# A change to a kernel

A Trainium2 kernel in raw Bass. Each change is traced through the code before it is run; then its result is given, and at the end why.

## The inputs

The reference program's inputs, by name, type and shape:

~~~text
L0_attn_hidden_states: float32 [4, 1024, 128]
L0_attn_W_in: float32 [512, 128]
L0_attn_W_out: float32 [128, 256]
L0_attn_conv_w_fwd: float32 [256, 4]
L0_attn_conv_b_fwd: float32 [256]
L0_attn_Wx_fwd: float32 [96, 256]
L0_attn_Wdt_fwd: float32 [256, 64]
L0_attn_bdt_fwd: float32 [256]
L0_attn_A_log_fwd: float32 [256, 16]
L0_attn_D_fwd: float32 [256]
L0_attn_conv_w_rev: float32 [256, 4]
L0_attn_conv_b_rev: float32 [256]
L0_attn_Wx_rev: float32 [96, 256]
L0_attn_Wdt_rev: float32 [256, 64]
L0_attn_bdt_rev: float32 [256]
L0_attn_A_log_rev: float32 [256, 16]
L0_attn_D_rev: float32 [256]
L0_ffn_weight: float32 [128, 128]
L0_ffn_ln_gamma: float32 [128]
L0_ffn_ln_beta: float32 [128]
~~~

## The kernel

This version passes the check below. Parts that the changes do not touch are left out, as marked.

~~~python
import concourse.bass as bass
from concourse import mybir
from contextlib import ExitStack
BATCH, SEQ, MODEL = 4, 1024, 128
INNER, STATES, TAPS, RANK = 256, 16, 4, 64
P = 128
DT = INNER // P
CHUNK = 512
CHUNKS = SEQ // CHUNK
TT = CHUNK // P
TILES = BATCH * SEQ // P
FWD, REV = 0, 1
# ... lines 13 to 26 stand in the diff
POOL_C = ((2, 6, 10, 14),) * NG
NPC = sum(len(states) for states in POOL_C)
NVC = NG * STATES - NPC
C_RING, C_BANKS = 4, 2
LN1_EPS, LN2_EPS, QUANT_EPS, QB = 1e-5, 1e-3, 1e-5, 128.0
# ... lines 32 to 37 left out
def build(nc, h, w_in, w_out, conv_w_f, conv_b_f, wx_f, wdt_f, bdt_f, alog_f, d_f,
# ... lines 39 to 46 left out
    with ExitStack() as ctx:
        def sb(name, shape, dt=f32):
            return ctx.enter_context(nc.sbuf_tensor(name, shape, dt))
# ... lines 50 to 53 left out
        ident = sb("ident", [P, P])
        select = sb("select", [P, STATES, P], bf16)
        w_in_t = sb("w_in_t", [P, 2 * INNER])
        w_mix_t = sb("w_mix_t", [P, 4, P])
# ... lines 58 to 63 stand in the diff
        d_col = sb("d_col", [P, 2, DT])
        neg_a = sb("neg_a", [P, 2, DT, STATES])
        gamma_col = sb("gamma_col", [P, 1])
        beta_col = sb("beta_col", [P, 1])
# ... lines 68 to 72 left out
        PAD = TAPS - 1
        x_pad = sb("x_pad", [P, DT, PAD + SEQ + PAD])
        silu_z = sb("silu_z", [P, DT, SEQ])
        xs = sb("xs", [P, 2, DT, CHUNK])
# ... lines 77 to 79 left out
        x_dbl = sb("x_dbl", [P, CHUNK])
# ... lines 81 to 90 left out
        hs = sb("hs", [P, RING, DT, CHUNK])
        ch = sb("ch", [P, RING, DT, CHUNK])
        carry = sb("carry", [P, DT, STATES])
# ... lines 94 to 106 left out
        tiny = sb("tiny", [P, 16])
# ... lines 108 to 116 left out
        bc_rows = nc.dram_tensor("bc_rows", (NG, 2 * STATES, CHUNK), f32).ap()
        y_ps = pb("y_ps", [P, DT, CHUNK])
        da_ps = pb("da_ps", [P, DA_BANKS, CHUNK])
        c_ps = pb("c_ps", [P, 2, CHUNK])
# ... lines 121 to 127 stand in the diff
         rstd1_ready, x1_ready, x1_kept, mv2_ready, rstd2_ready, xn_ready, xn_ps, xn_sb, max_ready, all_max,
         w_sum, w_sum_all, wq_ready, bias_last_ready, clipped, out_ps, z_ready, mv_last_ready,
# ... lines 130 to 136 stand in the diff
             "rstd1_ready x1_ready x1_kept mv2_ready rstd2_ready xn_ready xn_ps xn_sb max_ready all_max "
             "w_sum w_sum_all wq_ready bias_last_ready clipped out_ps z_ready mv_last_ready "
             "rstd_last_ready final_ready stored").split()]
        b_in = [sem(f"b_in{k}") for k in range(RING)]
        c_in = [sem(f"c_in{k}") for k in range(C_RING)]
        block = ctx.enter_context(nc.Block())
        def following(b, s):
            return (b, s + 1) if s + 1 < NG else (b + 1, 0)
# ... lines 145 to 176 left out
        def last_column(s):
            return CHUNK - 1 if GROUPS[s][0] == FWD else 0
        @block.sync
        def _(sp):
# ... lines 181 to 186 left out
            def load_conv(g, loaded):
                cw, cb = directions[g][:2]
                sp.dma_start(conv_w[:, g], cw.rearrange("(a p) k -> p a k", p=P)).then_inc(loaded, 16)
                per_channel(conv_b[:, g], cb).then_inc(loaded, 16)
# ... lines 191 to 249 left out
        def _(pool):
# ... lines 251 to 256 left out
            nc.gpsimd.memset(x_pad[:, :, PAD + SEQ:], 0.0).then_inc(pads_ready, 1)
            nc.gpsimd.memset(bc_parts[:], 0.0).then_inc(pads_ready, 1)
            nc.gpsimd.memset(above_one[:], 1.0 + 2.0 ** -23).then_inc(pads_ready, 1)
            nc.gpsimd.memset(minus_three_quarters[:], -0.75).then_inc(pads_ready, 1)
            nc.gpsimd.memset(half[:], -0.5).then_inc(half_ready, 1)
            def times_b(b, s, n):
# ... lines 263 to 265 left out
                pool.wait_ge(b_in[n % RING], 16 * (STATES // RING * group + n // RING + 1))
                if not (isinstance(group, int) and group == 0 and n < RING):
                    pool.wait_ge(scanned, DT * (STATES * group + n - RING + 1))
                nc.gpsimd.tensor_tensor(dbx[:, n % RING], dtx[:, s % 2],
                                        b_ring[:, n % RING, :].unsqueeze(1).to_broadcast([P, DT, CHUNK]),
                                        ALU.mult).then_inc(dbx_ready, 1)
            def times_c(b, s, n):
                group = NG * b + s
                pool.wait_ge(scanned, DT * (STATES * group + n + 1))
                slot = pool_c(0, s, n) % C_RING
                pool.wait_ge(c_in[slot], 16 * (NPC // C_RING * b + pool_c(0, s, n) // C_RING + 1))
                if not (isinstance(group, int) and group == 0 and n < RING):
                    pool.wait_ge(summed, STATES * group + n - RING + 1)
                nc.gpsimd.tensor_tensor(ch[:, n % RING], hs[:, n % RING],
                                        c_ring[:, slot, :].unsqueeze(1).to_broadcast([P, DT, CHUNK]),
                                        ALU.mult).then_inc(ch_pool, 1)
# ... lines 282 to 284 left out
            def batch(b, first, last):
                for s in range(NG):
                    for n in range(STATES):
                        if first and s == 1 and n == 0:
                            pool.wait_ge(w_sum, 1)
                            nc.gpsimd.partition_all_reduce(tiny[:, 1:2], tiny[:, 0:1], P, REDUCE.add).then_inc(w_sum_all, 1)
# ... lines 291 to 308 left out
            pool.wait_ge(max_ready, 2 * BATCH + 1)
            nc.gpsimd.partition_all_reduce(tiny[:, 5:6], tiny[:, 4:5], P, REDUCE.max).then_inc(all_max, 1)
# ... lines 311 to 316 left out
        def _(act):
            nc.scalar.preload_act_table_set(SILU)
            def copy_ht(b, c):
                act.wait_ge(ht_ps, CHUNKS * b + c + 1)
                bank = c_ps[:, c, :] if isinstance(b, int) and b == 0 else pre[:]
                nc.scalar.copy(h_t[:, c * CHUNK:(c + 1) * CHUNK], bank).then_inc(ht_sb, 1)
# ... lines 323 to 329 stand in the diff
            def copy_z(b, j):
                a, c = divmod(j, CHUNKS)
                if j == 0 and not (isinstance(b, int) and b == 0):
                    act.wait_ge(g_ready, CHUNKS * b)
                act.wait_ge(z_ps, DT * CHUNKS * b + j + 1)
                nc.scalar.copy(silu_z[:, a, c * CHUNK:(c + 1) * CHUNK], pre[:]).then_inc(z_raw, 1)
            def prepare(b, s, stage):
                q = NG * b + s
                g, c = GROUPS[s]
                par = s % 2
                zero = isinstance(q, int) and q == 0
                if stage == "tap0":
                    act.wait_ge(x_sb, DT * (CHUNKS * b + (1 if s == 0 else CHUNKS)))
                    if zero:
                        act.wait_ge(pads_ready, 5)
# ... lines 345 to 356 stand in the diff
                    if not zero:
                        act.wait_ge(u_ps, 2 * q)
                        act.wait_ge(bc_rest_ready, q)
                        act.wait_ge(rows_stored, 16 * q)
                    nc.scalar.copy(x_dbl[:], pre[:]).then_inc(x_dbl_sb, 1)
                    if not (isinstance(q, int) and q < 2):
                        act.wait_ge(c_ps_ready, vector_c(b, s - 1) if s else vector_c(b - 1, NG - 1))
                    nc.scalar.copy(bc_parts[0:64, par], pre[0:64, :]).then_inc(bc_hi, 1)
                if stage == "middle":
                    act.wait_ge(bc_rest_ready, q + 1)
                    nc.scalar.copy(bc_parts[32:64, par], bc_rest[32:64, :]).then_inc(bc_mid, 1)
                if stage in ("take u0", "take u1"):
# ... lines 369 to 373 left out
                    nc.scalar.activation(sp_e[:, a], u, ACT.Abs, bias=bdt[:, g, a:a + 1]).then_inc(u_taken, 1)
                    nc.scalar.activation(sp_r[:, a], u, ACT.Relu, bias=bdt[:, g, a:a + 1]).then_inc(u_taken, 1)
                if stage == "exp":
                    act.wait_ge(u_taken, 4 * (q + 1))
                    nc.scalar.activation(sp_e[:], sp_e[:], ACT.Exp, scale=-1.0).then_inc(sp_e_ready, 1)
                if stage == "square":
                    act.wait_ge(sp_e_ready, q + 1)
                    nc.scalar.activation(sp_s[:], sp_e[:], ACT.Square, bias=minus_three_quarters[:]).then_inc(sp_square, 1)
                if stage == "ln":
                    nc.scalar.activation(sp_l[:], sp_e[:], ACT.Ln, bias=above_one[:]).then_inc(sp_l_ready, 1)
            def silu_of_z(b, c):
# ... lines 385 to 390 stand in the diff
                tile = (SEQ // P) * b_e + (1 - h_e) * TT
                dst = x1[:, tile:tile + TT, :] if isinstance(tile, int) else x1[:, bass.ds(tile, TT), :]
                nc.scalar.copy(dst, xn[:]).then_inc(x1_kept, 1)
            def norm_out(b_e, h_e):
                e = 2 * b_e + h_e
                act.wait_ge(xn_ps, e + 1)
                col = (SEQ * b_e + (1 - h_e) * CHUNK)
                dst = xn_t[:, col:col + CHUNK] if isinstance(col, int) else xn_t[:, bass.ds(col, CHUNK)]
                nc.scalar.activation(dst, pre[:], ACT.Identity,
                                     scale=gamma_col[:], bias=beta_col[:]).then_inc(xn_sb, 1)
            def batch(b, first, last):
                for s in range(NG):
# ... lines 403 to 406 left out
                    for n in range(STATES):
                        if n == 0:
                            act.wait_ge(dt_ready, group + 1)
                        for half in (DT * n, DT * n + 1):
                            state, a = divmod(half, DT)
                            if half >= DA_BANKS:
                                act.wait_ge(scanned, DT * STATES * group + half - DA_BANKS + 1)
                            elif not (first and s == 0):
                                same_bank = max(k for k in range(DT * STATES) if k % DA_BANKS == half)
# ... lines 416 to 421 stand in the diff
                        for j in range(DT * CHUNKS):
                            if n == TAKE_PROJECTIONS[f"tz{j}"] and s == j // 2:
                                copy_z(b, j)
                        if s == 1 and not last:
                            for c in range(CHUNKS):
                                if n == TAKE_PROJECTIONS[f"th{c}"]:
                                    copy_ht(b + 1, c)
                        if s == 2 and not last:
                            for j in range(DT * CHUNKS):
                                if n == TAKE_PROJECTIONS[f"tp{j}"]:
                                    copy_x(b + 1, j)
                        if s == NG - 1 or (s == 0 and not first):
                            of, h_e = (b, 0) if s else (b - 1, 1)
                            if n == CLOSING["keep"]:
# ... lines 436 to 441 stand in the diff
                                silu_of_z(b, 2 - s)
                            nc.scalar.preload_act_table_set(EXP_LN)
            copy_ht(0, 0)
            copy_x(0, 0)
# ... lines 446 to 451 stand in the diff
            copy_x(0, 2)
            copy_x(0, 3)
            prepare(0, 1, "tap0")
            act.wait_ge(dt_cols_in, 16 * 6)
# ... lines 456 to 461 stand in the diff
            act.wait_ge(cols_in, 16 * 5)
            batches(act, batch)
            keep_x1(BATCH - 1, 1)
            norm_out(BATCH - 1, 1)
            per = TILES // BATCH
            for c in range(BATCH):
                act.wait_ge(bias_last_ready, c + 1)
                for m in range(per * c, per * (c + 1)):
                    ins = nc.scalar.activation(z_last[:, m, :], z_last[:, m, :], ACT.Identity,
                                               scale=rstd_last[:, m:m + 1], bias=bias_last[:, m:m + 1])
                ins.then_inc(final_ready, 1)
        @block.vector
        def _(dve):
            small = [0]
            def chained(ins):
                small[0] += 1
                ins.then_inc(small_dve, 1)
                dve.wait_ge(small_dve, small[0])
            dve.wait_ge(ident_ready, 1)
            chained(nc.vector.tensor_tensor(xn[:, 0, 0:32], ident[:, 0:32], ident[:, 32:64], ALU.add))
            chained(nc.vector.tensor_tensor(xn[:, 0, 0:32], xn[:, 0, 0:32], ident[:, 64:96], ALU.add))
            nc.vector.tensor_copy(select[:], xn[:, 0, STATES:2 * STATES].unsqueeze(2).to_broadcast([P, STATES, P])
# ... lines 484 to 489 stand in the diff
                nc.vector.tensor_copy(wdt_t[:].rearrange("p g a m -> p (g a m)"), da_ps[:, 2, :]).then_inc(weights_sb, 1)
                nc.vector.tensor_copy(wx_rev_t[:].rearrange("p a m -> p (a m)"), pre[:, 0:DT * P]).then_inc(weights_sb, 1)
            def constants():
                dve.wait_ge(a_exp, 1)
                nc.vector.tensor_scalar(neg_a[:], neg_a[:], -1.0, None, ALU.mult).then_inc(a_ready, 1)
                for g in range(2):
                    for a in range(DT):
                        nc.vector.tensor_scalar(diag_d[:, g, a, :], ident[:], d_col[:, g, a:a + 1], None,
                                                ALU.mult).then_inc(diag_ready, 1)
            def quantise_weight():
# ... lines 500 to 502 left out
                chained(nc.vector.reciprocal(tiny[:, 3:4], tiny[:, 3:4]))
                chained(nc.vector.tensor_scalar(w_q[:], w_raw[:], tiny[:, 3:4], ROUND, ALU.mult, ALU.add))
                chained(nc.vector.tensor_scalar(w_q[:], w_q[:], ROUND, 1.0, ALU.subtract, ALU.min))
                nc.vector.tensor_scalar(w_q[:], w_q[:], -1.0, None, ALU.max).then_inc(wq_ready, 1)
            def prepare(b, s, stage):
                q = NG * b + s
                g, c = GROUPS[s]
# ... lines 510 to 524 stand in the diff
                    nc.vector.tensor_tensor(bc_rest[:], x_dbl[0:64, :], bc_parts[0:64, par],
                                            ALU.subtract).then_inc(bc_rest_ready, 1)
                if stage == "third":
                    dve.wait_ge(bc_mid, q + 1)
                    nc.vector.tensor_tensor(bc_parts[64:96, par], bc_rest[32:64, :], bc_parts[32:64, par],
                                            ALU.subtract).then_inc(bc_ready, 1)
                if stage == "series":
                    dve.wait_ge(sp_square, q + 1)
                    nc.vector.scalar_tensor_tensor(sp_s[:], sp_s[:], 39.0 / 16.0, sp_e[:],
                                                   ALU.add, ALU.mult).then_inc(sp_cube, 1)
                if stage == "min":
                    dve.wait_ge(sp_cube, q + 1)
                    dve.wait_ge(sp_l_ready, q + 1)
                    nc.vector.scalar_tensor_tensor(sp_s[:], sp_l[:], 3.0, sp_s[:],
                                                   ALU.mult, ALU.min).then_inc(sp_min, 1)
                if stage == "dt":
                    dve.wait_ge(sp_min, q + 1)
                    if not (isinstance(q, int) and q < 2):
                        dve.wait_ge(da_ready, DT * STATES * (q - 1))
                    nc.vector.scalar_tensor_tensor(dt[:, par], sp_s[:], 1.0 / 3.0, sp_r[:],
                                                   ALU.mult, ALU.add).then_inc(dt_ready, 1)
                if stage == "dtx":
                    dve.wait_ge(dt_ready, q + 1)
                    dve.wait_ge(xs_ready, q + 1)
                    if not (isinstance(q, int) and q < 2):
                        dve.wait_ge(dbx_ready, STATES * (q - 1))
                    nc.vector.tensor_tensor(dtx[:, par], dt[:, par], xs[:, par], ALU.mult).then_inc(dtx_ready, 1)
            def times_c(b, s, n):
                group = NG * b + s
                dve.wait_ge(c_ps_ready, vector_c(b, s, n) + 1)
                dve.wait_ge(scanned, DT * (STATES * group + n + 1))
                if not (isinstance(group, int) and group == 0 and n < RING):
                    dve.wait_ge(summed, STATES * group + n - RING + 1)
# ... lines 558 to 567 stand in the diff
                dve.wait_ge(silu_z_ready, e + 1)
                if not (isinstance(e, int) and e == 0):
                    dve.wait_ge(o_ps, e)
                nc.vector.tensor_tensor(gated[:], y_ps[:], silu_z[:, :, chunk_of(s)], ALU.mult).then_inc(g_ready, 1)
# ... lines 572 to 576 left out
            def aggregate(mv, mv_ready):
                for j in range(TT):
                    ins = nc.vector.bn_aggr(mv[:, j, :], stats[:, j, :])
                ins.then_inc(mv_ready, 1)
            def add_eps(e, mv, mv_ready, eps):
                dve.wait_ge(mv_ready, 2 * e + 1)
                nc.vector.tensor_scalar(mv[:, :, 1], mv[:, :, 1], eps, None, ALU.add).then_inc(mv_ready, 1)
            def norm_first(b, h_e, n):
                e = 2 * b + h_e
                tile0 = (1 - h_e) * TT
                if n == CLOSING["residual"]:
                    dve.wait_ge(h_res_ready, 16 * (b + 1))
                    dve.wait_ge(o_ps, e + 1)
                    nc.vector.tensor_tensor(resid[:], pre[:].rearrange("p (t m) -> p t m", t=TT),
                                            h_res[:, tile0:tile0 + TT, :], ALU.add).then_inc(resid_ready, 1)
                if n == CLOSING["mean1"]:
                    aggregate(mv1, mv1_ready)
                if n == CLOSING["scale1"]:
                    dve.wait_ge(rstd1_ready, e + 1)
                    for j in range(TT):
                        nc.vector.tensor_scalar(xn[:, j, :], resid[:, j, :], mv1[:, j, 0:1], rstd1[:, j:j + 1],
                                                ALU.subtract, ALU.mult).then_inc(x1_ready, 1)
                if n == CLOSING["mean2"]:
                    aggregate(mv2, mv2_ready)
                if n == CLOSING["scale2"]:
                    dve.wait_ge(x1_kept, e + 1)
                    dve.wait_ge(rstd2_ready, e + 1)
                    for j in range(TT):
                        nc.vector.tensor_scalar(xn[:, j, :], xn[:, j, :], mv2[:, j, 0:1], rstd2[:, j:j + 1],
                                                ALU.subtract, ALU.mult).then_inc(xn_ready, 1)
            def norm_second(b, h_e, n):
                e = 2 * b + h_e
                if n == CLOSING["residual"]:
                    dve.wait_ge(resid_ready, e + 1)
# ... lines 611 to 618 left out
            def largest(b, h_e):
                e = 2 * b + h_e
                dve.wait_ge(xn_sb, e + 1)
# ... lines 622 to 625 left out
            def batch(b, first, last):
                for s in range(NG):
# ... lines 628 to 630 left out
                    for n in range(STATES):
# ... lines 632 to 637 left out
                        for a in range(DT):
                            idx = STATES * group + n
                            dve.wait_ge(da_ready, DT * idx + a + 1)
                            if a == 0:
                                dve.wait_ge(dbx_ready, idx + 1)
                                if n >= RING:
                                    wait_c_product(dve, b, s, n - RING)
# ... lines 645 to 657 stand in the diff
                                                         in_scan_order(dbx[:, n % RING, a, :], s),
                                                         initial, ALU.mult, ALU.add).then_inc(scanned, 1)
                        if s == NG - 1:
                            norm_first(b, 0, n)
                        if s == 0 and not first:
                            norm_first(b - 1, 1, n)
                        if n:
                            prev = (b, s, n - 1)
# ... lines 666 to 673 stand in the diff
                            gate(b, 2)
                        if n == CLOSING["gate"] and s == 0 and not first:
                            gate(b - 1, 3)
                        if s == NG - 1:
                            norm_second(b, 0, n)
                        if s == 0 and not first:
# ... lines 680 to 690 left out
            prepare(0, 1, "tap1")
            prepare(0, 0, "rest")
            prepare(0, 1, "tap2")
            prepare(0, 0, "third")
            prepare(0, 1, "tap3")
            for stage in ("series", "min", "dt", "dtx"):
# ... lines 697 to 702 stand in the diff
            gate(BATCH - 1, 3)
            for n in range(STATES):
                for layer in range(2):
                    if n == CLOSING[f"mean{layer + 1}"]:
                        statistics_wait(2 * BATCH - 1, layer)
                norm_first(BATCH - 1, 1, n)
                norm_second(BATCH - 1, 1, n)
            largest(BATCH - 1, 1)
            gamma, inverse, scale_in, scale_out, scale, limit, minus_limit = (tiny[:, k:k + 1] for k in range(5, 12))
            dve.wait_ge(max_ready, 2 * BATCH)
            nc.vector.tensor_reduce(tiny[:, 4:5], part_max[:], X, ALU.max).then_inc(max_ready, 1)
            dve.wait_ge(all_max, 1)
# ... lines 715 to 732 stand in the diff
                for i in range(2):
                    j = 2 * c + i
                    dve.wait_ge(out_ps, j + 1)
                    t = slice(j * TT, (j + 1) * TT)
                    nc.vector.scalar_tensor_tensor(z_last[:, t, :].rearrange("p t m -> p (t m)"), last_bank(j),
                                                   scale, x1[:, t, :].rearrange("p t m -> p (t m)"),
                                                   ALU.mult, ALU.add).then_inc(z_ready, 1)
# ... lines 740 to 744 left out
                dve.wait_ge(stats_ready, 2 * TT * 2 * BATCH + per * (c + 1))
                for m in range(per):
                    ins = nc.vector.bn_aggr(mv_last[:, t0 + m, :], stats_last[:, t0 + m, :])
                ins.then_inc(mv_last_ready, 1)
                dve.wait_ge(mv_last_ready, 2 * c + 1)
                nc.vector.tensor_scalar(mv_last[:, t0:t0 + per, 1], mv_last[:, t0:t0 + per, 1], LN1_EPS, None,
                                        ALU.add).then_inc(mv_last_ready, 1)
            def last_bias(c):
                t = slice(c * per, (c + 1) * per)
                dve.wait_ge(rstd_last_ready, c + 1)
                nc.vector.scalar_tensor_tensor(bias_last[:, t], mv_last[:, t, 0], -1.0, rstd_last[:, t],
                                               ALU.mult, ALU.mult).then_inc(bias_last_ready, 1)
# ... lines 757 to 762 left out
        def _(pe):
            pe.wait_ge(ident_ready, 1)
            def transpose_w_in():
                pe.wait_ge(w_in_in, 16)
                for q in range(4):
                    ins = nc.tensor.transpose(y_ps[:, 0, q * P:(q + 1) * P], w_in_raw[:, q, :], ident[:])
                ins.then_inc(weights_ps, 1)
            def transpose_weights():
                pe.wait_ge(weights_in, 16 * 9)
                pe.wait_ge(raw_zero, 1)
                for a in range(DT):
                    nc.tensor.transpose(y_ps[:, 1, a * P:(a + 1) * P], w_out_raw[:, a * P:(a + 1) * P], ident[:])
                    ins = nc.tensor.transpose(y_ps[:, 1, (2 + a) * P:(3 + a) * P], wx_raw[:, 0, a * P:(a + 1) * P], ident[:])
                ins.then_inc(weights_ps, 1)
                for g in range(2):
                    for a in range(DT):
# ... lines 779 to 784 stand in the diff
            def wx_half(g, a):
                return w_mix_t[:, 2 + a, :] if g == FWD else wx_rev_t[:, a, :]
            def transpose_h(b, c):
                if c == 0:
                    pe.wait_ge(h_in_ready, 16 * (b + 1))
                    if not (isinstance(b, int) and b == 0):
                        pe.wait_ge(z_raw, DT * CHUNKS * b)
                elif not (isinstance(b, int) and b == 0):
                    pe.wait_ge(ht_sb, CHUNKS * b + c)
                bank = c_ps[:, c, :] if isinstance(b, int) and b == 0 else pre[:]
                for t in range(TT):
                    ins = nc.tensor.transpose(bank[:, t * P:(t + 1) * P], h_in[:, c * TT + t, :], ident[:])
                ins.then_inc(ht_ps, 1)
            def project_x(b, j):
                c, a = divmod(j, DT)
                bank = pre[:]
                if isinstance(b, int) and b == 0:
                    pe.wait_ge(ht_sb, c + 1)
                    bank = first_x_bank(j)
                elif j == 0:
                    pe.wait_ge(ht_sb, CHUNKS * (b + 1))
                    pe.wait_ge(u_taken, 4 * NG * b)
                else:
                    pe.wait_ge(x_sb, DT * CHUNKS * b + j)
                nc.tensor.matmul(bank, w_in_t[:, a * P:(a + 1) * P], h_t[:, c * CHUNK:(c + 1) * CHUNK],
                                 start=True, stop=True).then_inc(x_ps, 1)
            def project_z(b, j, first=False):
                a, c = divmod(j, CHUNKS)
                if j == 0 and first:
                    pe.wait_ge(u_taken, 4 * 2)
                elif j == 0:
                    pe.wait_ge(resid_ready, CHUNKS * b)
                elif j == 2:
                    pe.wait_ge(u_taken, 4 * (NG * b + 3))
                else:
# ... lines 820 to 829 stand in the diff
            def make_u(b, s, a):
                q = NG * b + s
                bank = pre[:]
                if a == 0:
                    pe.wait_ge(x_dbl_sb, q + 1)
                    pe.wait_ge(bc_hi, q + 1)
                elif isinstance(q, int) and q == 0:
                    bank = first_x_bank(3)
                else:
                    pe.wait_ge(u_taken, 4 * q + 2)
                nc.tensor.matmul(bank, wdt_t[:, GROUPS[s][0], a, :], x_dbl[:], start=True, stop=True).then_inc(u_ps, 1)
            def broadcast_c(b, s, n):
                group, k = NG * b + s, vector_c(0, s, n)
                if n == 0:
                    pe.wait_ge(bc_ready, group + 1)
# ... lines 845 to 848 left out
            def add_state(b, s, n):
                wait_c_product(pe, b, s, n)
                for a in range(DT):
                    ins = nc.tensor.matmul(y_ps[:, a, :], ident[:], ch[:, n % RING, a, :], start=False,
                                           stop=n == STATES - 1 and s != 1)
                ins.then_inc(summed, 1)
            def start_sum(b, s, first):
# ... lines 856 to 859 left out
                elif s == 0:
                    pe.wait_ge(g_ready, CHUNKS * b)
                elif s == 1:
                    pe.wait_ge(y_saved, b + 1)
                elif s == 3:
                    pe.wait_ge(g_ready, CHUNKS * b + 1)
# ... lines 866 to 869 left out
            def output_product(b, h_e, last):
                e = 2 * b + h_e
                pe.wait_ge(g_ready, e + 1)
                if h_e == 0 and last:
                    pe.wait_ge(u_taken, 4 * NG * BATCH)
                elif h_e == 0:
                    pe.wait_ge(u_taken, 4 * (NG * (b + 1) + 1))
                elif last:
                    pe.wait_ge(xn_sb, e)
                else:
                    pe.wait_ge(u_taken, 4 * (NG * (b + 1) + 2))
                for t in range(TT):
                    for a in range(DT):
                        ins = nc.tensor.matmul(pre[:, t * P:(t + 1) * P], gated[:, a, t * P:(t + 1) * P],
                                               w_mix_t[:, a, :], start=a == 0, stop=a == DT - 1)
                ins.then_inc(o_ps, 1)
# ... lines 886 to 902 stand in the diff
                            broadcast_c(b, s, n)
                        if not (last and s == NG - 1):
# ... lines 905 to 910 stand in the diff
                                output_product(of, h_e, last and s == NG - 1)
                            if n == CLOSING["transpose"]:
                                transpose_norm(of, h_e)
                        for j in range(DT * CHUNKS):
                            if n == PROJECTIONS[f"z{j}"] and s == j // 2:
                                project_z(b, j, first)
                        if s == 1 and not last:
                            for c in range(CHUNKS):
                                if n == PROJECTIONS[f"h{c}"]:
                                    transpose_h(b + 1, c)
                        if s == 2 and not last:
                            for j in range(DT * CHUNKS):
# ... lines 923 to 929 stand in the diff
                            add_state(b - 1, NG - 1, n - 2 + STATES)
                        if n == CLOSING["start sum"]:
                            start_sum(b, s, first)
                        for m in ADDED_AT[n]:
                            add_state(b, s, m)
            transpose_h(0, 0)
            transpose_h(0, 1)
            transpose_w_in()
# ... lines 938 to 943 stand in the diff
            pe.wait_ge(weights_sb, 4)
            pe.wait_ge(select_ready, 1)
            make_x_dbl(0, 0, (weights_sb, 4))
            make_u(0, 0, 0)
# ... lines 948 to 954 stand in the diff
            output_product(BATCH - 1, 1, True)
            transpose_norm(BATCH - 1, 1)
            pe.wait_ge(wq_ready, 1)
            pe.wait_ge(xn_sb, 2 * BATCH)
            for j in range(2 * BATCH):
                pe.wait_ge(clipped, j + 1)
                bank = last_bank(j)
                for t in range(TT):
                    k = (j * TT + t) * P
                    ins = nc.tensor.matmul(bank[:, t * P:(t + 1) * P], xn_t[:, k:k + P], w_q[:], start=True, stop=True)
                ins.then_inc(out_ps, 1)
# ... lines 966 to 983 left out
~~~

## The check

Each version is built for the chip and then run in the instruction-level simulator with its race detector on. The run must end, and the outputs must be finite and agree with the reference within bounds. A version can fail by a data race, a semaphore race, a deadlock, NaN or inf, wrong values, a read of memory that it has not written, or a refusal by the build. The simulator fills memory that was never written with NaN and refuses most reads of bytes that still belong to an earlier tile.

## Change 1, to the kernel above

~~~diff
--- before.py
+++ after.py
@@ -13,14 +13,15 @@
 GROUPS = ((FWD, 0), (FWD, 1), (REV, 1), (REV, 0))
 NG = len(GROUPS)
 RING = 4
-FIRST_STAGES = {"tap0": 10, "tap1": 10, "tap2": 11, "tap3": 12, "silu": 14, "x_dbl": 14}
+FIRST_STAGES = {"tap0": 10,  "tap1": 10, "tap2": 11, "tap3": 12, "silu": 14, "x_dbl": 14}
 LATER_STAGES = {"copy x_dbl": 0, "rest": 0, "u0": 0, "u1": 2, "take u0": 2, "middle": 3, "third": 3,
                 "take u1": 4, "exp": 5, "square": 6, "series": 6, "ln": 7, "min": 7, "dt": 8, "dtx": 9}
-PROJECTIONS = {"z0": 6, "z1": 8, "z2": 4, "z3": 6, "h0": 8, "h1": 10, "p0": 4, "p1": 6, "p2": 8, "p3": 10}
-TAKE_PROJECTIONS = {"tz0": 8, "tz1": 10, "tz2": 6, "tz3": 8, "th0": 10, "th1": 12, "tp0": 6, "tp1": 8, "tp2": 10, "tp3": 12}
-CLOSING = {"save": 3, "start sum": 3, "gate": 2, "output": 4, "residual": 5, "mean1": 6, "deviation1": 7,
+CONVOLVE = (10, 12, 12, 10)
+PROJECTIONS = {"z0": 6, "z1": 8, "z2": 4, "z3": 7, "h0": 8, "h1": 10, "p0": 4, "p1": 6, "p2": 8, "p3": 9}
+TAKE_PROJECTIONS = {"tz0": 7, "tz1": 10, "tz2": 6, "tz3": 8, "th0": 10, "th1": 12, "tp0": 6, "tp1": 8, "tp2": 10, "tp3": 12}
+CLOSING = {"save": 3, "start sum": 3, "gate": 1, "output": 4, "residual": 5, "mean1": 6, "deviation1": 7,
            "scale1": 8, "mean2": 9, "deviation2": 10, "keep": 10, "scale2": 11, "transpose": 12,
-           "affine": 14, "largest": 15}
+           "affine": 14, "largest": 14}
 ADDED_AT = ((), (), ()) + ((0,), (1, 2)) + tuple((n - 2,) for n in range(5, STATES))
 DA_BANKS = 3
 ROWS_AT = 12
@@ -58,6 +59,7 @@
         wx_rev_t = sb("wx_rev_t", [P, DT, P])
         wdt_t = sb("wdt_t", [P, 2, DT, P])
         diag_d = sb("diag_d", [P, 2, DT, P])
+        diag_conv = sb("diag_conv", [P, 2, TAPS, P])
         conv_w = sb("conv_w", [P, 2, DT, TAPS])
         conv_b = sb("conv_b", [P, 2, DT])
         bdt = sb("bdt", [P, 2, DT])
@@ -121,7 +123,7 @@
         pre = pb("pre", [P, CHUNK])
         (w_in_in, conv_in, weights_in, dt_cols_in, cols_in, ident_zero, ident_ready, pads_ready, raw_zero, half_ready, small_dve, select_ready, weights_ps,
          weights_sb, a_exp, a_ready, diag_ready, h_in_ready, h_res_ready, ht_ps, ht_sb, x_ps, x_sb, z_ps,
-         z_raw, silu_z_ready, tap0, conv, xs_ready, x_dbl_ps, x_dbl_sb, bc_hi, bc_rest_ready, bc_mid, bc_ready,
+         z_raw, silu_z_ready, diag_conv_ready, conv_ps, conv_sb, tap0, conv, xs_ready, x_dbl_ps, x_dbl_sb, bc_hi, bc_rest_ready, bc_mid, bc_ready,
          u_ps, u_taken, sp_e_ready, sp_l_ready, sp_square, sp_cube, sp_min, dt_ready, dtx_ready,
          rows_stored, dbx_ready, da_ready, scanned, carried, c_ps_ready, ch_vector,
          ch_pool, summed, y_saved, g_ready, o_ps, resid_ready, stats_ready, mv1_ready,
@@ -130,7 +132,7 @@
          rstd_last_ready, final_ready, stored) = [sem(n) for n in (
              "w_in_in conv_in weights_in dt_cols_in cols_in ident_zero ident_ready pads_ready raw_zero half_ready small_dve select_ready weights_ps "
              "weights_sb a_exp a_ready diag_ready h_in_ready h_res_ready ht_ps ht_sb x_ps x_sb z_ps "
-             "z_raw silu_z_ready tap0 conv xs_ready x_dbl_ps x_dbl_sb bc_hi bc_rest_ready bc_mid bc_ready "
+             "z_raw silu_z_ready diag_conv_ready conv_ps conv_sb tap0 conv xs_ready x_dbl_ps x_dbl_sb bc_hi bc_rest_ready bc_mid bc_ready "
              "u_ps u_taken sp_e_ready sp_l_ready sp_square sp_cube sp_min dt_ready dtx_ready "
              "rows_stored dbx_ready da_ready scanned carried c_ps_ready ch_vector "
              "ch_pool summed y_saved g_ready o_ps resid_ready stats_ready mv1_ready "
@@ -323,7 +325,7 @@
             def copy_x(b, j):
                 c, a = divmod(j, DT)
                 if j == 0 and not (isinstance(b, int) and b == 0):
-                    act.wait_ge(conv, 6 * NG * b)
+                    act.wait_ge(conv, (TAPS - 1) * NG * b)
                 act.wait_ge(x_ps, DT * CHUNKS * b + j + 1)
                 bank = first_x_bank(j) if isinstance(b, int) and b == 0 else pre[:]
                 nc.scalar.copy(x_pad[:, a, PAD + c * CHUNK:PAD + (c + 1) * CHUNK], bank).then_inc(x_sb, 1)
@@ -345,12 +347,15 @@
                     if not (isinstance(q, int) and q < 2):
                         act.wait_ge(summed, STATES * (q - 2) + 1)
                         act.wait_ge(dtx_ready, q - 1)
-                    for a in range(DT):
-                        at = c * CHUNK + (0 if g == FWD else 2 * PAD)
-                        nc.scalar.activation(xs[:, par, a, :], x_pad[:, a, at:at + CHUNK], ACT.Identity,
-                                             scale=conv_w[:, g, a, 0:1], bias=conv_b[:, g, a:a + 1]).then_inc(tap0, 1)
+                    at = c * CHUNK + (0 if g == FWD else 2 * PAD)
+                    nc.scalar.activation(xs[:, par, 1, :], x_pad[:, 1, at:at + CHUNK], ACT.Identity,
+                                         scale=conv_w[:, g, 1, 0:1], bias=conv_b[:, g, 1:2]).then_inc(tap0, 1)
+                if stage == "take conv":
+                    act.wait_ge(conv_ps, q + 1)
+                    nc.scalar.activation(xs[:, par, 0, :], pre[:], ACT.Identity, bias=conv_b[:, g, 0:1]).then_inc(conv_sb, 1)
                 if stage == "silu":
-                    act.wait_ge(conv, 6 * (q + 1))
+                    act.wait_ge(conv_sb, q + 1)
+                    act.wait_ge(conv, (TAPS - 1) * (q + 1))
                     nc.scalar.activation(xs[:, par], xs[:, par], ACT.Silu).then_inc(xs_ready, 1)
                 if stage == "copy x_dbl":
                     act.wait_ge(x_dbl_ps, q + 1)
@@ -385,6 +390,10 @@
                 act.wait_ge(z_raw, DT * CHUNKS * (b + 1))
                 part = silu_z[:, :, c * CHUNK:(c + 1) * CHUNK]
                 nc.scalar.activation(part, part, ACT.Silu).then_inc(silu_z_ready, 1)
+            def keep_state(b, s, n):
+                act.wait_ge(scanned, DT * (STATES * (NG * b + s) + n + 1))
+                nc.scalar.copy(carry[:, :, n:n + 1],
+                               hs[:, n % RING, :, last_column(s):last_column(s) + 1]).then_inc(carried, 1)
             def keep_x1(b_e, h_e):
                 e = 2 * b_e + h_e
                 act.wait_ge(x1_ready, TT * (e + 1))
@@ -416,6 +425,10 @@
                                 act.wait_ge(scanned, DT * STATES * (group - 1) + same_bank + 1)
                             nc.scalar.activation(da_ps[:, half % DA_BANKS, :], dt[:, s % 2, a, :], ACT.Exp,
                                                  scale=neg_a[:, g, a, state:state + 1]).then_inc(da_ready, 1)
+                        if n >= 2 and s in (0, 2):
+                            keep_state(b, s, n - 2)
+                        elif n < 2 and s in (1, 3):
+                            keep_state(b, s - 1, n - 2 + STATES)
                         if n == CLOSING["save"] and s == 1:
                             act.wait_ge(summed, STATES * group)
                             nc.scalar.copy(y_fwd[:], y_ps[:]).then_inc(y_saved, 1)
@@ -436,6 +449,8 @@
                                 keep_x1(of, h_e)
                             if n == CLOSING["affine"]:
                                 norm_out(of, h_e)
+                        if n == CONVOLVE[s] + 2 and not (last and s >= NG - 2):
+                            prepare(*following(*following(b, s)), "take conv")
                         prepares(prepare, b, s, n, last)
                         if n == FIRST_STAGES["silu"]:
                             if s in (1, 2):
@@ -446,6 +461,7 @@
             copy_x(0, 1)
             act.wait_ge(conv_in, 16 * 2)
             prepare(0, 0, "tap0")
+            prepare(0, 0, "take conv")
             copy_ht(0, 1)
             prepare(0, 0, "silu")
             nc.scalar.preload_act_table_set(EXP_LN)
@@ -456,6 +472,7 @@
             for stage in LATER_STAGES:
                 prepare(0, 0, stage)
             nc.scalar.activation(neg_a[:], neg_a[:], ACT.Exp).then_inc(a_exp, 1)
+            prepare(0, 1, "take conv")
             prepare(0, 1, "silu")
             nc.scalar.preload_act_table_set(EXP_LN)
             act.wait_ge(a_ready, 1)
@@ -484,6 +501,12 @@
                                   ).then_inc(select_ready, 1)
             dve.wait_ge(weights_ps, 1)
             nc.vector.tensor_copy(w_in_t[:], y_ps[:, 0, :]).then_inc(weights_sb, 1)
+            def make_diag_conv(g):
+                for k in range(TAPS):
+                    nc.vector.tensor_scalar(diag_conv[:, g, k, :], ident[:], conv_w[:, g, 0, k:k + 1], None,
+                                            ALU.mult).then_inc(diag_conv_ready, 1)
+            dve.wait_ge(conv_in, 16 * 2)
+            make_diag_conv(FWD)
             def copy_weights():
                 dve.wait_ge(weights_ps, 4)
                 nc.vector.tensor_copy(w_mix_t[:].rearrange("p a m -> p (a m)"), y_ps[:, 1, :]).then_inc(weights_sb, 1)
@@ -510,15 +533,14 @@
                 par = s % 2
                 if stage in ("tap1", "tap2", "tap3"):
                     k = int(stage[-1])
-                    for a in range(DT):
-                        if k == 1:
-                            dve.wait_ge(tap0, DT * q + a + 1)
-                        else:
-                            dve.wait_ge(conv, 6 * q + DT * (k - 2) + a + 1)
-                        at = c * CHUNK + (k if g == FWD else 2 * PAD - k)
-                        nc.vector.scalar_tensor_tensor(xs[:, par, a, :], x_pad[:, a, at:at + CHUNK],
-                                                       conv_w[:, g, a, k:k + 1], xs[:, par, a, :],
-                                                       ALU.mult, ALU.add).then_inc(conv, 1)
+                    if k == 1:
+                        dve.wait_ge(tap0, q + 1)
+                    else:
+                        dve.wait_ge(conv, (TAPS - 1) * q + k - 1)
+                    at = c * CHUNK + (k if g == FWD else 2 * PAD - k)
+                    nc.vector.scalar_tensor_tensor(xs[:, par, 1, :], x_pad[:, 1, at:at + CHUNK],
+                                                   conv_w[:, g, 1, k:k + 1], xs[:, par, 1, :],
+                                                   ALU.mult, ALU.add).then_inc(conv, 1)
                 if stage == "rest":
                     dve.wait_ge(x_dbl_sb, q + 1)
                     dve.wait_ge(bc_hi, q + 1)
@@ -558,10 +580,6 @@
                 nc.vector.tensor_tensor(ch[:, n % RING], hs[:, n % RING],
                                         c_ps[:, vector_c(0, s, n) % C_BANKS, :].unsqueeze(1).to_broadcast([P, DT, CHUNK]),
                                         ALU.mult).then_inc(ch_vector, 1)
-            def keep_state(b, s, n):
-                dve.wait_ge(scanned, DT * (STATES * (NG * b + s) + n + 1))
-                nc.vector.tensor_copy(carry[:, :, n:n + 1],
-                                      hs[:, n % RING, :, last_column(s):last_column(s) + 1]).then_inc(carried, 1)
             def gate(b, s):
                 e = 2 * b + (1 if s == 3 else 0)
                 dve.wait_ge(summed, STATES * (NG * b + s + 1))
@@ -645,13 +663,15 @@
                                 elif not (first and s == 0):
                                     pb_, ps_ = (b, s - 1) if s else (b - 1, NG - 1)
                                     wait_c_product(dve, pb_, ps_, n - RING + STATES)
+                                if n >= RING and starts:
+                                    dve.wait_ge(carried, STATES * (2 * b + s // 2) + n - RING + 1)
+                                elif n < RING and not starts:
+                                    dve.wait_ge(carried, STATES * (2 * b + s // 2) + n - RING + STATES + 1)
                             if starts:
                                 initial = 0.0
                             else:
                                 initial = carry[:, a, n:n + 1]
-                                if n == 0 and a == 0:
-                                    dve.wait_ge(carried, STATES * (2 * b + s // 2) + 1)
-                                elif a == 0:
+                                if a == 0 and n >= RING:
                                     dve.wait_ge(carried, STATES * (2 * b + s // 2) + n + 1)
                             nc.vector.tensor_tensor_scan(in_scan_order(hs[:, n % RING, a, :], s),
                                                          in_scan_order(da_ps[:, da_bank(n, a), :], s),
@@ -666,8 +686,6 @@
                         else:
                             prev = (b, s - 1, STATES - 1) if s else (b - 1, NG - 1, STATES - 1)
                         if not (first and s == 0 and n == 0):
-                            if prev[1] in (0, 2):
-                                keep_state(*prev)
                             if prev[2] not in POOL_C[prev[1]]:
                                 times_c(*prev)
                         if n == CLOSING["gate"] and s == 3:
@@ -697,6 +715,7 @@
                 prepare(0, 0, stage)
             constants()
             dve.wait_ge(cols_in, 16 * 5)
+            make_diag_conv(REV)
             nc.vector.tensor_reduce(tiny[:, 0:1], w_raw[:], X, ALU.add, apply_absolute_value=True).then_inc(w_sum, 1)
             batches(dve, batch)
             times_c(BATCH - 1, NG - 1, STATES - 1)
@@ -715,18 +734,20 @@
             nc.vector.tensor_scalar(limit, gamma, (QB - QUANT_EPS) / QB, None, ALU.mult).then_inc(small_dve, 1)
             small[0] += 1
             chained(nc.vector.tensor_scalar(minus_limit, gamma, -(QB - QUANT_EPS) / QB, None, ALU.mult))
-            for c in range(2 * BATCH):
+            def clip(c):
                 t = slice(c * CHUNK, (c + 1) * CHUNK)
                 nc.vector.tensor_scalar(xn_t[:, t], xn_t[:, t], limit, minus_limit, ALU.min, ALU.max).then_inc(clipped, 1)
-                small_step = {0: lambda: nc.vector.reciprocal(inverse, gamma),
-                              1: lambda: nc.vector.tensor_scalar(scale_in, inverse, QB, None, ALU.mult),
-                              2: lambda: nc.vector.tensor_scalar(scale_out, gamma, tiny[:, 2:3], 1.0 / QB, ALU.mult, ALU.mult),
-                              3: lambda: nc.vector.tensor_tensor(scale, scale_in, scale_out, ALU.mult)}.get(c)
-                if small_step:
-                    dve.wait_ge(small_dve, small[0])
-                    small_step().then_inc(small_dve, 1)
-                    small[0] += 1
-            dve.wait_ge(small_dve, small[0])
+            clip(0)
+            clip(1)
+            chained(nc.vector.reciprocal(inverse, gamma))
+            clip(2)
+            chained(nc.vector.tensor_scalar(scale_in, inverse, QB, None, ALU.mult))
+            clip(3)
+            chained(nc.vector.tensor_scalar(scale_out, gamma, tiny[:, 2:3], 1.0 / QB, ALU.mult, ALU.mult))
+            clip(4)
+            chained(nc.vector.tensor_tensor(scale, scale_in, scale_out, ALU.mult))
+            for c in range(5, 2 * BATCH):
+                clip(c)
             per = TILES // BATCH
             def last_sum(c):
                 t0 = c * per
@@ -779,6 +800,7 @@
                         k = DT * g + a
                         ins = nc.tensor.transpose(da_ps[:, 2, k * P:(k + 1) * P], wdt_raw[:, g, a, :], ident[:])
                 ins.then_inc(weights_ps, 1)
+                pe.wait_ge(conv_sb, 1)
                 for a in range(DT):
                     ins = nc.tensor.transpose(pre[:, a * P:(a + 1) * P], wx_raw[:, 1, a * P:(a + 1) * P], ident[:])
                 ins.then_inc(weights_ps, 1)
@@ -820,10 +842,23 @@
                     pe.wait_ge(z_raw, DT * CHUNKS * b + j)
                 nc.tensor.matmul(pre[:], w_in_t[:, INNER + a * P:INNER + (a + 1) * P],
                                  h_t[:, c * CHUNK:(c + 1) * CHUNK], start=True, stop=True).then_inc(z_ps, 1)
-            def make_x_dbl(b, s, pre_before):
+            def convolve(b, s, pre_before):
+                g, c = GROUPS[s]
+                q = NG * b + s
+                pe.wait_ge(x_sb, DT * (CHUNKS * b + (1 if s == 0 else CHUNKS)))
+                pe.wait_ge(diag_conv_ready, TAPS * (g + 1))
+                if pre_before:
+                    pe.wait_ge(*pre_before)
+                for k in range(TAPS):
+                    at = c * CHUNK + (k if g == FWD else 2 * PAD - k)
+                    ins = nc.tensor.matmul(pre[:], diag_conv[:, g, k, :], x_pad[:, 0, at:at + CHUNK],
+                                           start=k == 0, stop=k == TAPS - 1)
+                ins.then_inc(conv_ps, 1)
+            def make_x_dbl(b, s, pre_before=None):
                 g, c = GROUPS[s]
                 pe.wait_ge(xs_ready, NG * b + s + 1)
-                pe.wait_ge(*pre_before)
+                if pre_before:
+                    pe.wait_ge(*pre_before)
                 for a in range(DT):
                     ins = nc.tensor.matmul(pre[:], wx_half(g, a), xs[:, s % 2, a, :], start=a == 0, stop=a == DT - 1)
                 ins.then_inc(x_dbl_ps, 1)
@@ -886,17 +921,20 @@
             def transpose_norm(b, h_e):
                 e = 2 * b + h_e
                 pe.wait_ge(xn_ready, TT * (e + 1))
-                if h_e == 0 or (isinstance(b, int) and b == BATCH - 1):
+                if isinstance(b, int) and b == BATCH - 1:
                     pe.wait_ge(resid_ready, e + 1)
+                elif h_e == 0:
+                    pe.wait_ge(conv_sb, NG * (b + 1) + 2)
                 else:
-                    pe.wait_ge(z_raw, DT * CHUNKS * (b + 1) + 2)
+                    pe.wait_ge(conv_sb, NG * (b + 1) + 3)
                 for t in range(TT):
                     ins = nc.tensor.transpose(pre[:, t * P:(t + 1) * P], xn[:, t, :], ident[:])
                 ins.then_inc(xn_ps, 1)
             def batch(b, first, last):
-                before = ((xn_sb, 2 * b) if not first else (z_raw, 2),
-                          (ht_sb, CHUNKS * (b + 2)) if not last else (z_raw, DT * CHUNKS * (b + 1)),
-                          (x_sb, DT * CHUNKS * (b + 2)), (xn_sb, 2 * b + 1))
+                before_conv = ((z_raw, DT * CHUNKS * b + 2),
+                               (ht_sb, CHUNKS * (b + 2)) if not last else (z_raw, DT * CHUNKS * (b + 1)),
+                               (x_sb, DT * CHUNKS * (b + 2)), (resid_ready, 2 * b + 1))
+                before_x_dbl = ((xn_sb, 2 * b) if not first else None, None, None, (xn_sb, 2 * b + 1))
                 for s in range(NG):
                     for n in range(STATES):
                         if n not in POOL_C[s]:
@@ -905,6 +943,8 @@
                             for a in range(DT):
                                 if n == LATER_STAGES[f"u{a}"]:
                                     make_u(*following(b, s), a)
+                        if n == CONVOLVE[s] and not (last and s >= NG - 2):
+                            convolve(*following(*following(b, s)), before_conv[s])
                         if s == NG - 1 or (s == 0 and not first):
                             of, h_e = (b, 0) if s else (b - 1, 1)
                             if n == CLOSING["output"]:
@@ -923,7 +963,7 @@
                                 if n == PROJECTIONS[f"p{j}"]:
                                     project_x(b + 1, j)
                         if n == FIRST_STAGES["x_dbl"] and not (last and s >= NG - 2):
-                            make_x_dbl(*following(*following(b, s)), before[s])
+                            make_x_dbl(*following(*following(b, s)), before_x_dbl[s])
                         if n < 2 and s:
                             add_state(b, s - 1, n - 2 + STATES)
                         elif n < 2 and not first:
@@ -938,6 +978,7 @@
             pe.wait_ge(weights_sb, 1)
             project_x(0, 0)
             project_x(0, 1)
+            convolve(0, 0, None)
             transpose_weights()
             project_x(0, 2)
             project_x(0, 3)
@@ -948,7 +989,8 @@
             pe.wait_ge(x_sb, DT * CHUNKS)
             make_u(0, 0, 1)
             pe.wait_ge(select_ready, 1)
-            make_x_dbl(0, 1, (u_taken, 4))
+            convolve(0, 1, (u_taken, 4))
+            make_x_dbl(0, 1)
             batches(pe, batch)
             add_state(BATCH - 1, NG - 1, STATES - 2)
             add_state(BATCH - 1, NG - 1, STATES - 1)
~~~

### Trace

1. Hunks in the diff's order.
 - Schedule tables: `CONVOLVE` is new; z3, p3, tz0, "gate" and "largest" move.
 - `diag_conv` [P, 2, TAPS, P]: 4 KiB per partition of SBUF.
 - Semaphores `diag_conv_ready`, `conv_ps` and `conv_sb`, added in both lists.
 - `copy_x`: the `conv` count drops from 6 to 3 per group.
 - ACT `prepare`: tap0 handles only half 1; "take conv" evacuates `pre` into `xs[:, par, 0]`; silu waits on both halves.
 - `keep_state` moves from DVE to ACT (`carry`, `carried`), with new DVE waits.
 - ACT batch and prologue: calls of "take conv".
 - DVE: `make_diag_conv`; taps for half 1 only; the final clip is unrolled.
 - PE: `convolve` reads `x_pad[:, 0]` and writes `pre`; new waits for `pre` in `transpose_weights`, `transpose_norm`, `before_conv` and `before_x_dbl`.

2. Names. Both lists insert the three semaphores between `silu_z_ready` and `tap0`, so the binding is aligned. The 4 KiB of growth cannot be set against a total, because many allocations are left out.

3. Tap counts. `tap0` rises once per group, and tap1 waits `q + 1`. `conv` rises three times per group; for k=2 the wait is 3q+1, for k=3 it is 3q+2, and silu waits 3(q+1). For q=0: 1, 2, 3. For q=15: 46, 47, 48. These agree. The `copy_x` wait at b=1 is 12, which is four groups of three.

4. Does `copy_x(b+1, 0)` overwrite columns that PE still reads? The last `convolve` of batch b is q=4b+3, issued at s=1, n=12. ACT executes "take conv" at s=1, n=14, with `act.wait_ge(conv_ps, q + 1)`, before its copy at s=2, n=6. That wait closes it.

5. The bank `pre`, one group at a time.
 - s=0: output at 4 (not in the first batch), z0, z1, convolve at 10, transpose at 12, x_dbl at 14. The convolve waits `z_raw` 4b+2; the transpose, called with b-1, waits `conv_sb` NG*b+3. Conv counts are 2 from the prologue and one per group, so q=4b+2 gives 4b+3. x_dbl waits `xn_sb` 2b.
 - s=1: z2, z3, h0, h1, convolve at 12. `ht_sb` 2(b+2) is the count after both copies; in the last batch `z_raw` 4(b+1) stands in.
 - s=2: p0 to p3, convolve at 12, `x_sb` 4(b+2): matching.
 - s=3: output at 4, its reader at `resid_ready` 2b+1, convolve at 10, transpose at `conv_sb` 4(b+1)+2, where q=4(b+1)+1 is the newest. x_dbl waits `xn_sb` 2b+1.
 - x_dbl without a `pre` wait follows `xs_ready`, incremented by ACT after its wait on `conv_sb`.
 Every turn has its reader waited for.

6. Is `xs[:, par, 0]` free when "take conv" writes? The waits of tap0 on `summed` and `dtx_ready` stand earlier on ACT (n=10 against 12 or 14), and silu at 14 comes after "take conv" in the body. Closed for the printed lines.

7. `keep_state` on ACT. State n-2 is kept at trip n, waiting for its scan; states 14 and 15 at trips 0 and 1 of the next group. DVE at s=0, n=4 waits `carried` 1, given at ACT trip 2. At s=1, n=0 it waits 13, given at ACT s=0, trip 14; n=3 waits 16, given at s=1, trip 1, which needs scans already made. At n=4 the wait is 5, already passed. At s=2 the carry of state n is overwritten only after a later scan of the same n, so the s=1 reads are over. No cycle appears.

8. "gate" at n=1: `times_c` of state 15 is issued by DVE at n=0, and PE adds it at n=1, so DVE does not wait on its own later work. "largest" at 14 waits `xn_sb` from ACT trip 14, which needs only exps and scans up to that trip. Both close.

9. The clip tail: each small operation from `minus_limit` on is `chained`, so `scale` has completed before the chunk loop. `xn_t[:, t]` is clipped once per c, and `clipped` still counts eight.

10. Writers of what `convolve(0, 0, None)` reads. GROUPS[0] is (FWD, 0), so `at = c * CHUNK + k` runs 0, 1, 2, 3. The k=0 operand is `x_pad[:, 0, 0:512]`. `copy_x` writes `PAD + c * CHUNK` upward, so columns 3 to 514 for chunk 0. Columns 0, 1 and 2 are the left pad and come from another writer.

11. Who writes columns 0..2? The printed Pool memset covers only `x_pad[:, :, PAD + SEQ:]`. Printed increments of `pads_ready` are four, while tap0 waits for 5; the fifth lies in the omitted Pool lines just before, and is evidently the left pad. ACT guards its read with `act.wait_ge(pads_ready, 5)`.

12. Does PE have any such guard? `convolve` waits `x_sb` 2, `diag_conv_ready` 4, and no `pre_before`.
 - `x_sb` 2 is reached by `copy_x(0, 0)` and `copy_x(0, 1)`, before ACT's `prepare(0, 0, "tap0")`, which holds the `pads_ready` wait.
 - `diag_conv_ready` follows DVE's waits on `ident_ready`, `small_dve`, `weights_ps` and `conv_in`.
 - PE's earlier waits are `ident_ready`, `h_in_ready` and `w_in_in`; its wait on `raw_zero` is in `transpose_weights`, after this convolve.
 None names `pads_ready`. Only an identity finished after the left-pad memset could order them. Those Pool lines are omitted, but the printed right-pad memset continues the pad group, which suggests the pads follow the identity.

13. Might the old path cover it? Formerly DVE tap1 read these columns behind `tap0`, after ACT's wait. The PE read bypasses that chain. The Trainium skill's overview page states that the engines run in parallel and synchronize only through semaphores; hence PE's read of columns 0..2 and Pool's write are unordered. In time the memset probably lands long before the weights' DMA finishes, so a refused read of memory not yet written is less likely than a report by the race detector.

14. Later convolutions: (0,1) reads columns 512 to 1026, no pad. The reverse ones read the right pad, but PE has by then waited on `xs_ready`, which follows ACT's `pads_ready` wait. Reverse diagonals: `TAPS * (g + 1)` = 8, made after DVE's `cols_in` wait; the matching load lines are omitted.

15. Weighing: bank turns, counts and the carry move hold in the printed lines. The one open access is the first k=0 matmul's read of the left pad, on every schedule unguarded by `pads_ready`. The forecast is a data race on `x_pad` between the Pool memset and PE, met in the prologue; the residual doubt is the omitted order of Pool's opening lines.

Verdict before the run: it fails with a data race (chance of passing: 14 in 100).

### Result

The version failed with a data race.

~~~text
RaceCondition: Single-core race (core 0)
READ(x_pad) without proper synchronization with prior op WRITE(x_pad) which is Pool instruction #9, but this READ is only synchronized with Pool instructions through #7.
Prior Instruction I-731 :  PL Memset out=[dt.float32@x_pad_set:[[2060, 128], [1030, 2], [1, 3]]] mode=Const constant=0  update:S[pads_ready]++1
Current Instruction I-7488 :  PE Matmult wait:S[diag_conv_ready]>=4 out=[dt.float32@pre_set:[[512, 128], [1, 512]]] in=[dt.float32@x_pad_set:[[2060, 128], [1, 512]], dt.float32@diag_conv_set:[[1024, 128], [1, 128]]] start_tensor_calc=True stop_tensor_calc=False tile_size=(128, 128) tile_position=(0, 0) 
~~~

## Trying a fix

Steps 10 to 13 found this. The message's write is Pool instruction #9, the three-column memset that raises `pads_ready`; the read is the `convolve(0, 0, None)` Matmult, ordered only through Pool #7. PE needs ACT's own wait, `pads_ready` 5, before that call; step 14 covers later convolutions.

~~~diff
--- before.py
+++ after.py
@@ -979,4 +979,5 @@
             project_x(0, 0)
             project_x(0, 1)
+            pe.wait_ge(pads_ready, 5)
             convolve(0, 0, None)
             transpose_weights()
~~~

The count 5 is the one on which ACT's tap0 already relies, so PE then follows both pad memsets, and its later convolutions inherit that order. The printed Pool memsets wait for nothing from PE, so a deadlock is unlikely. The risk left is a second fault behind the first: the reuse of `pre` in the prologue, where `first_x_bank` is left out, or the move of `keep_state`. The printed counts of both hold, so passing is likely. Chance of passing: 84 in 100.

The patched version passed the check.

The run confirms that the added `pe.wait_ge(pads_ready, 5)` removes the report and exposes no second fault in the simulator; the patched version was not run on a chip. The patch cures the fault with a real edge from Pool to PE and keeps the whole change. Count 5 also makes PE wait for memsets that this product does not read, such as that of `bc_parts`. The wait could equally stand inside `convolve`.

## Why change 1 failed

The deciding rule is in the Trainium skill's architecture overview: engines synchronize only through semaphores, and unsynced access to one memory is a real hazard.

Before the change, ACT itself read columns 0 to 511 for tap 0 after `act.wait_ge(pads_ready, 5)`, and DVE's tap 1, which starts at column 1, followed `tap0`.

A chip could therefore read stale pad bytes, though likely seldom (not run).

The trace in hindsight. The forecast was right. Steps 10 to 12 decided it: columns 0 to 2 are read and PE has no `pads_ready` wait.

Step 8 is false in "which needs only exps and scans up to that trip": `norm_out` at ACT trip 14 also waits `xn_ps`, which PE's transpose at trip 12 raises. Its conclusion, that "largest" closes, stands.

Step 12 is false in "PE's earlier waits are `ident_ready`, `h_in_ready` and `w_in_in`": `weights_sb` 1 and `ht_sb` 1 also come first; neither waits for the pads in printed code.

Step 13 is false in "Formerly DVE tap1 read these columns": at k=1 DVE read from column 1, and column 0 was read only by ACT's tap 0.

Step 14 is false in "The reverse ones read the right pad": (REV, 0) starts at 6 down to 3 and reads columns 3 to 517; (REV, 1) reaches 1029. Its conclusion, that later convolutions are ordered after the pads, stands.

Step 15 is false in "The one open access": the k=1 and k=2 matmuls also read left-pad columns, 1 and 2, without the wait. One wait ahead of the call covers all three.

Steps 11 and 12 rested on Pool's left-out lines, and step 7 on the unprinted `starts`. The message settles the doubt about identity order, since PE's order with Pool ended short of the memset. Step 2's open space question is settled by the build, and the patched version's pass bears out the bank turns and the move of `keep_state` in the simulator.

To carry over. When an operation moves to another engine, list every writer of each byte it reads, padding included, and check that the new engine is ordered after each, by its own wait or through a chain of waits that reaches it, since the old engine's chain of waits does not move with it.
